# A change to a kernel

A Trainium2 kernel in Tile. Each change is traced through the code before it is run; then its result is given, and at the end why.

## The inputs

From the reference program:

~~~python
kernel_name = 'mk_hybrid_d2_jaxref_r8_0173d2'
~~~

The reference program's inputs, by name, type and shape:

~~~text
L0_attn_a_u: float32 [8, 512, 128]
L0_attn_a_a_params: float32 [64]
L0_attn_a_B_w: float32 [128, 128]
L0_attn_a_C_w: float32 [128, 128]
L0_attn_a_D: float32 [128]
L0_attn_b_Wq: float32 [4, 128, 128]
L0_attn_b_bq: float32 [4, 128]
L0_attn_b_Wk: float32 [4, 128, 128]
L0_attn_b_bk: float32 [4, 128]
L0_attn_b_Wv: float32 [4, 128, 128]
L0_attn_b_bv: float32 [4, 128]
L0_attn_b_Wo: float32 [4, 128, 128]
L0_attn_b_bo: float32 [4, 128]
L0_attn_b_W1: float32 [4, 128, 512]
L0_attn_b_b1: float32 [4, 512]
L0_attn_b_W2: float32 [4, 512, 128]
L0_attn_b_b2: float32 [4, 128]
L0_attn_b_ln1_s: float32 [4, 128]
L0_attn_b_ln1_b: float32 [4, 128]
L0_attn_b_ln2_s: float32 [4, 128]
L0_attn_b_ln2_b: float32 [4, 128]
L0_attn_b_lnf_s: float32 [128]
L0_attn_b_lnf_b: float32 [128]
L0_ffn_W1: float32 [512, 128]
L0_ffn_b1: float32 [512]
L0_ffn_W2: float32 [128, 512]
L0_ffn_b2: float32 [128]
L0_ffn_scale: float32 []
L1_attn_a_ln1_g: float32 [128]
L1_attn_a_ln1_b: float32 [128]
L1_attn_a_Wqkv: float32 [128, 384]
L1_attn_a_bqkv: float32 [384]
L1_attn_a_Wo: float32 [128, 128]
L1_attn_a_bo: float32 [128]
L1_attn_a_ln2_g: float32 [128]
L1_attn_a_ln2_b: float32 [128]
L1_attn_a_W1: float32 [128, 512]
L1_attn_a_b1: float32 [512]
L1_attn_a_W2: float32 [512, 128]
L1_attn_a_b2: float32 [128]
L1_attn_b_up_w: float32 [256, 128]
L1_attn_b_gate_w: float32 [256, 128]
L1_attn_b_conv_w: float32 [256, 4]
L1_attn_b_conv_b: float32 [256]
L1_attn_b_q_w: float32 [64, 256]
L1_attn_b_k_w: float32 [64, 256]
L1_attn_b_g_w: float32 [64, 256]
L1_attn_b_g_b: float32 [64]
L1_attn_b_tau_w: float32 [64, 256]
L1_attn_b_tau_b: float32 [64]
L1_attn_b_ig_w1: float32 [16, 256]
L1_attn_b_ig_w2: float32 [256, 16]
L1_attn_b_ig_b2: float32 [256]
L1_attn_b_residual_weight: float32 [256]
L1_attn_b_norm_weight: float32 [256]
L1_attn_b_down_w: float32 [128, 256]
L1_ffn_norm_scale: float32 [128]
L1_ffn_w_router: float32 [8, 128]
L1_ffn_w_up: float32 [8, 704, 128]
L1_ffn_w_down: float32 [8, 128, 352]
~~~

## The kernel

This version passes the check below. Parts that the changes do not touch are left out, as marked.

~~~python
import math
from contextlib import ExitStack
import numpy as np
import concourse.bass as bass
import concourse.tile as tile
from concourse import mybir
from concourse._compat import with_exitstack
F32 = mybir.dt.float32
I32 = mybir.dt.int32
AF = mybir.ActivationFunctionType
ALU = mybir.AluOpType
AX = mybir.AxisListType
PSUM = bass.MemoryType.PSUM
P = 128
B = 8
S = 512
D = 128
NT = S // P
PHASES = ("rotate", "lora", "encoder", "lora", "causal", "moe", "gated", "moe")
def braid(steps, width=2, lag=4):
    steps, live = iter(steps), []
    more = True
    while more or live:
        if more and len(live) < width and (not live or live[-1][1] >= lag):
            new = next(steps, None)
            more = new is not None
            if more:
                live.append([new, 0])
        for one in list(live):
            one[1] += 1
            if next(one[0], one) is one:
                live.remove(one)
class Net:
    def __init__(self, ctx, tc, drams, offsets):
        self.tc, self.nc = tc, tc.nc
        self.drams, self.offsets = drams, offsets
        self.const = ctx.enter_context(tc.tile_pool(name="const", bufs=1))
        self.small = ctx.enter_context(tc.tile_pool(name="small", bufs=4))
        self.work = ctx.enter_context(tc.tile_pool(name="work", bufs=2))
        self.psum = ctx.enter_context(tc.tile_pool(name="psum", bufs=2, space=PSUM))
        self.turn = 0
        self.x = self.const.tile([P, B * NT, D], F32, name="x")
        self.packs = {}
    def ps(self, shape, tag="a"):
        return self.psum.tile(shape, F32, tag=tag, name=f"ps_{tag}", bufs={"a": 4, "b": 2, "c": 2}[tag])
    def load(self, name, pool=None, queue=None, parts=1, rows=None):
        dram = self.drams[name]
        n = dram.shape[1]
        if rows:
            dram = dram.to_broadcast([rows, n])
        t = (pool or self.const).tile([dram.shape[0], n], dram.dtype, name=f"w_{name}")
        step = -(-n // parts)
        for at in range(0, n, step):
            (queue or self.nc.sync).dma_start(t[:, at : at + step], dram[:, at : at + step])
        fields = {}
        for key, (at, shape) in self.offsets[name].items():
            v = t[:, at : at + math.prod(shape)]
            if len(shape) == 2:
                v = v.rearrange("p (a b) -> p a b", b=shape[1])
            elif len(shape) == 3:
                v = v.rearrange("p (a b c) -> p a b c", b=shape[1], c=shape[2])
            fields[key] = v
        self.packs[name] = fields
        return fields
    def evac(self, out, in_):
        self.turn += 1
        if self.turn % 2:
            self.nc.scalar.copy(out, in_)
        else:
            self.nc.vector.tensor_copy(out, in_)
    def rsqrt(self, out, in_, n, eps, scale=1.0):
        nc = self.nc
        v = self.small.tile([P, n], F32, name="rs_v")
        nc.vector.tensor_scalar(v, in_, scale, eps, ALU.mult, ALU.add)
        nc.gpsimd.tensor_tensor(out, v, self.mhalf[:, :n], ALU.pow)
    def norm(self, src, dst, n=NT):
        nc = self.nc
        st = self.small.tile([P, n, 6], F32, name="ln_st")
        mv = self.small.tile([P, n, 2], F32, name="ln_mv")
        rs = self.small.tile([P, n], F32, name="ln_rs")
# ... lines 81 to 84 left out
        for t in range(n):
            nc.vector.tensor_scalar(
                dst[:, t, :], src[:, t, :], mv[:, t, 0:1], rs[:, t : t + 1], ALU.subtract, ALU.mult
            )
    def flip(self, src, dst, scale=None, bias=None, tag="b"):
        nc = self.nc
        pt = self.ps([P, NT, P], tag)
        for t in range(NT):
            nc.tensor.transpose(pt[:, t, :], src[:, t, :], self.ident)
        flat = pt.rearrange("p t d -> p (t d)")
        if scale is None:
            self.evac(dst, flat)
        elif bias is None:
            nc.scalar.activation(dst, flat, AF.Copy, scale=scale)
        else:
            nc.scalar.activation(dst, flat, AF.Identity, scale=scale, bias=bias)
    def xb(self, b):
        return self.x[:, b * NT : (b + 1) * NT, :]
    def zin(self, b):
        z = self.work.tile([P, NT, D], F32, name="z")
        self.norm(self.xb(b), z)
        return z
    def add_bias(self, x, bias):
        self.nc.gpsimd.tensor_tensor(x, x, bias[:, None, :].to_broadcast([P, NT, D]), ALU.add)
    def add_x(self, b, what):
        self.nc.vector.tensor_tensor(self.xb(b), self.xb(b), what, ALU.add)
def rotate_block(k):
# ... lines 112 to 114 left out
    with tc.tile_pool(name="rot", bufs=1) as pool, tc.tile_pool(name="rot_t", bufs=2) as tmp:
        h = pool.tile([P, B, S], F32, name="h")
        zt = pool.tile([P, B, S], F32, name="zt_all")
# ... lines 118 to 123 left out
        cs = pool.tile([P, lv], F32, name="cs")
        sn = pool.tile([P, lv], F32, name="sn")
        t = pool.tile([P, 6], F32, name="eig")
# ... lines 127 to 135 left out
        sq = pool.tile([P, 2 * lv], F32, name="eig_sq")
# ... lines 137 to 144 left out
        ra = pool.tile([P, lv, P], F32, name="ra")
        rb = pool.tile([P, lv, P], F32, name="rb")
        wt = pool.tile([P, lv, P], F32, name="wt")
        for i in range(lv):
            c0, s0 = cs[:, i : i + 1], sn[:, i : i + 1]
            u = tmp.tile([P, P], F32, name="u")
            v = tmp.tile([P, P], F32, name="v")
# ... lines 152 to 155 left out
        for at in range(0, lv, 4):
# ... lines 157 to 160 left out
            nc.vector.tensor_scalar(wt[:, at : at + n, :], pw, 1.0 / P, None, ALU.mult)
        def level(i, first, count):
            d = 1 << i
            seqs = min(max(1, S // count), B // 2)
            for b in range(0, B, seqs):
                to = h[:, b : b + seqs, first : first + (count - 1) * 2 * d + 1 : 2 * d]
                of = h[:, b : b + seqs, first - d : first - d + (count - 1) * 2 * d + 1 : 2 * d]
                ph = k.ps([P, seqs, count])
                nc.tensor.matmul(ph, wt[:, i, :], of, start=True, stop=True)
                nc.vector.tensor_tensor(to, to, ph, ALU.add)
# ... lines 171 to 174 left out
        dg = pool.tile([P, P], F32, name="dg")
        nc.vector.tensor_scalar(dg, k.ident, k.col["D"], None, ALU.mult)
# ... lines 177 to 183 left out
def lora_block(k):
    nc, tc = k.nc, k.tc
    w = k.packs["f"]
    with tc.tile_pool(name="lora", bufs=2) as pool:
        def steps(b):
# ... lines 189 to 191 left out
            zt = k.work.tile([P, S], F32, name="zt")
# ... lines 193 to 196 left out
            left = pool.tile([4, 2, D], F32, name="left")
            nc.vector.tensor_scalar(left, pt[:, 0:2, :], k.col["scale"][0:4, :], None, ALU.mult)
            e1 = pool.tile([4, 4, D], F32, name="e1")
            e2 = pool.tile([4, 4, 4, 32], F32, name="e2")
# ... lines 201 to 211 left out
            w1 = pool.tile([P, 512], F32, name="w1e")
            w2 = pool.tile([P, 4, D], F32, name="w2e")
# ... lines 214 to 229 left out
        braid((steps(b) for b in range(B)), lag=2)
def mlp_up(k, pool, ht, w1, b1, func):
    nc = k.nc
    g = pool.tile([P, 4, S], F32, name="mlp_g")
    for c in range(4):
        ph = k.ps([P, S])
        nc.tensor.matmul(ph, w1[:, c * P : (c + 1) * P], ht, start=True, stop=True)
        nc.scalar.activation(g[:, c, :], ph, func, bias=b1[:, c : c + 1])
    return g
def mlp_down(k, g, w2):
    nc = k.nc
    py = k.ps([P, NT, D], "c")
    for t in range(NT):
        for c in range(4):
            nc.tensor.matmul(
                py[:, t, :], g[:, c, t * P : (t + 1) * P], w2[:, c, :], start=(c == 0), stop=(c == 3)
            )
    return py
def project(k, at, w, bias=None, tag="c"):
    nc = k.nc
    py = k.ps([P, NT, D], tag)
    for t in range(NT):
        nc.tensor.matmul(py[:, t, :], at[:, t * P : (t + 1) * P], w, start=True, stop=bias is None)
        if bias is not None:
            nc.tensor.matmul(py[:, t, :], k.ones, bias[0:1], start=False, stop=True)
    return py
def encoder_block(k):
    nc, tc = k.nc, k.tc
    w = k.packs["e"]
    col, row = k.col, k.row
    H, DK, L = 16, 8, 4
    with tc.tile_pool(name="enc1", bufs=1) as one, tc.tile_pool(name="enc", bufs=2) as pool:
        xe = one.tile([P, B * NT, D], F32, name="xe")
        bq1 = one.tile([P, L], F32, name="bq1")
# ... lines 264 to 269 left out
        def steps(l, b):
# ... lines 271 to 274 left out
            hn = k.work.tile([P, NT, D], F32, name="hn")
# ... lines 276 to 278 left out
            ht = k.work.tile([P, S], F32, name="zt")
# ... lines 280 to 283 left out
            qm = pool.tile([P, S], F32, name="qm")
            nc.vector.tensor_scalar(qm, pq, col["e_bq"][:, l : l + 1], 0.0, ALU.add, ALU.min)
            nc.scalar.activation(qm, qm, AF.Exp)
            qp = pool.tile([P, S], F32, name="qp")
            nc.vector.scalar_tensor_tensor(qp, pq, bq1[:, l : l + 1], qm, ALU.add, ALU.max)
            kp = pool.tile([P, NT, D], F32, name="kp")
            vx = pool.tile([P, NT, D + 1], F32, name="vx")
            nc.gpsimd.memset(vx[:, :, D : D + 1], 1.0)
            for u in range(2):
# ... lines 293 to 297 left out
                km = pool.tile([P, 2, D], F32, name="km")
# ... lines 299 to 308 left out
            kv = pool.tile([P, D + H], F32, name="kv")
            nc.vector.tensor_tensor(kv[:, 0:D], pkv[:, 0:D], w["block8"], ALU.mult)
            ks = k.small.tile([P, 1], F32, name="ks")
# ... lines 312 to 314 left out
            at = pool.tile([P, NT, D], F32, name="at")
            for u in range(2):
# ... lines 317 to 320 left out
                den = k.small.tile([P, 2, H], F32, name="den")
# ... lines 322 to 331 left out
            att = pool.tile([P, S], F32, name="att")
# ... lines 333 to 336 left out
            hn = k.work.tile([P, NT, D], F32, name="hn")
# ... lines 338 to 340 left out
            ht = k.work.tile([P, S], F32, name="zt")
# ... lines 342 to 346 left out
        braid((steps(l, b) for l in range(L) for b in range(B)), lag=5)
        sc, bi = k.lnf[:, 0:1, :], k.lnf[:, 1:2, :]
        for b in range(B):
            y = k.work.tile([P, NT, D], F32, name="z")
# ... lines 351 to 354 left out
def causal_block(k):
    nc, tc = k.nc, k.tc
    w = k.packs["l"]
    col, row = k.col, k.row
    H, DK = 16, 8
    with tc.tile_pool(name="cau", bufs=2) as pool, tc.tile_pool(name="cau4", bufs=4) as ahead:
        for b in range(B):
            z = k.zin(b)
            hn = k.work.tile([P, NT, D], F32, name="hn")
            k.norm(z, hn)
            ht = k.work.tile([P, S], F32, name="zt")
            k.flip(hn, ht, col["l_ln1s"], col["l_ln1b"])
            rot = []
            for i, (cos, sin) in enumerate((("cosq", "sinq"), ("cosk", "sink"))):
# ... lines 369 to 371 left out
                ra = pool.tile([P, S], F32, name="ra")
                rb = pool.tile([P, S], F32, name="rb")
# ... lines 374 to 376 left out
                r = pool.tile([P, S], F32, name=f"rot{i}")
# ... lines 378 to 380 left out
            qm = pool.tile([P, 4, S], F32, name="qm4")
# ... lines 382 to 384 left out
            v = pool.tile([P, NT, D], F32, name="vtok")
            k.evac(v, pv)
            o = pool.tile([P, NT, D], F32, name="o")
            dens, pos = {}, {}
            def scores(t, h):
                nk = (t + 1) * P
                if h == 0:
                    dens[t] = k.small.tile([P, H], F32, name="sden")
# ... lines 393 to 398 left out
                sm = ahead.tile([P, S], F32, name="sm")
                least = k.small.tile([P, 1], F32, name="least")
# ... lines 401 to 410 left out
                pr = ahead.tile([P, S], F32, name="pr")
# ... lines 412 to 415 left out
            def turn(t, h, pr):
                pt = k.ps([P, NT, P], "b")
                for u in range(t + 1):
                    nc.tensor.transpose(pt[:, u, :], pr[:, u * P : (u + 1) * P], k.ident)
                prt = ahead.tile([P, NT, P], F32, name="prt")
                k.evac(prt[:, 0 : t + 1, :], pt[:, 0 : t + 1, :])
                return prt
            def values(t, h, prt):
# ... lines 424 to 431 left out
                if h == H - 1:
                    nc.vector.reciprocal(dens[t], dens[t])
                    nc.vector.tensor_tensor(
                        o[:, t, :].rearrange("p (h d) -> p h d", d=DK),
                        pos[t].rearrange("p (h d) -> p h d", d=DK),
                        dens[t][:, :, None].to_broadcast([P, H, DK]),
                        ALU.mult,
                    )
            waiting, turned = [], []
            for t in range(NT):
                for h in range(H):
                    waiting.append((t, h, scores(t, h)))
                    if len(waiting) > 3:
                        one = waiting.pop(0)
                        turned.append((*one[:2], turn(*one)))
                    if len(turned) > 1:
                        values(*turned.pop(0))
            for one in waiting:
                turned.append((*one[:2], turn(*one)))
                values(*turned.pop(0))
            for one in turned:
                values(*one)
            ot = pool.tile([P, S], F32, name="ot")
            k.flip(o, ot)
            pp = project(k, ot, w["wo"])
            k.add_bias(z, row["l_bo"])
            nc.vector.tensor_tensor(z, z, pp, ALU.add)
            k.add_x(b, z)
            hn = k.work.tile([P, NT, D], F32, name="hn")
            k.norm(z, hn)
            ht = k.work.tile([P, S], F32, name="zt")
            k.flip(hn, ht, col["l_ln2s"], col["l_ln2b"])
            k.add_bias(k.xb(b), row["l_b2"])
            g = mlp_up(k, pool, ht, w["w1"], col["l_b1"], AF.Gelu)
            k.add_x(b, mlp_down(k, g, w["w2"]))
def moe_block(k, out=None):
    nc, tc = k.nc, k.tc
    w = k.packs["m"]
    E, HID = 8, 352
    BIG = 1.0e30
    with tc.tile_pool(name="moe", bufs=2) as pool, tc.tile_pool(name="moe3", bufs=3) as p3:
        for b in range(B):
            z = k.zin(b)
            k.add_x(b, z)
            ss = k.small.tile([P, NT], F32, name="m_ss")
            rs = k.small.tile([P, NT], F32, name="m_rs")
            hn = k.work.tile([P, NT, D], F32, name="hn")
            for t in range(NT):
                nc.scalar.activation(hn[:, t, :], z[:, t, :], AF.Square, accum_out=ss[:, t : t + 1])
            k.rsqrt(rs, ss, NT, 1e-6, 1.0 / D)
            xn = pool.tile([P, NT, D], F32, name="xn")
            for t in range(NT):
                nc.vector.tensor_scalar(xn[:, t, :], z[:, t, :], rs[:, t : t + 1], None, ALU.mult)
            xt = k.work.tile([P, S], F32, name="zt")
            k.flip(xn, xt, k.col["m_ns"])
            ps = k.ps([P, NT, E], "b")
            for t in range(NT):
                nc.tensor.matmul(ps[:, t, :], xt[:, t * P : (t + 1) * P], w["wr"], start=True, stop=True)
            r = pool.tile([P, 8, NT, E], F32, name="rt")
            s, e, key, hot1, s2, hot2, c = (r[:, i] for i in range(7))
            m = k.small.tile([P, 6, NT], F32, name="rm")
            def wide(i):
                return m[:, i, :, None].to_broadcast([P, NT, E])
            rev = w["rev"][:, None, :].to_broadcast([P, NT, E])
            nc.vector.tensor_copy(s, ps)
            nc.vector.tensor_reduce(m[:, 0, :], s, AX.X, ALU.max)
            nc.vector.tensor_tensor(e, s, wide(0), ALU.subtract)
            nc.scalar.activation(e, e, AF.Exp)
            nc.vector.tensor_reduce(m[:, 1, :], e, AX.X, ALU.add)
            nc.vector.reciprocal(m[:, 2, :], m[:, 1, :])
            nc.vector.tensor_tensor(key, s, wide(0), ALU.is_equal)
            nc.vector.tensor_tensor(key, key, rev, ALU.mult)
            nc.vector.tensor_reduce(m[:, 3, :], key, AX.X, ALU.max)
            nc.vector.tensor_tensor(hot1, key, wide(3), ALU.is_equal)
            nc.vector.scalar_tensor_tensor(s2, hot1, -BIG, s, ALU.mult, ALU.add)
            nc.vector.tensor_reduce(m[:, 4, :], s2, AX.X, ALU.max)
            nc.vector.tensor_tensor(key, s2, wide(4), ALU.is_equal)
            nc.vector.tensor_tensor(key, key, rev, ALU.mult)
            nc.vector.tensor_reduce(m[:, 5, :], key, AX.X, ALU.max)
            nc.vector.tensor_tensor(hot2, key, wide(5), ALU.is_equal)
            nc.vector.tensor_tensor(hot1, hot1, hot2, ALU.add)
            nc.vector.tensor_tensor(e, e, hot1, ALU.mult)
            nc.vector.tensor_tensor(c, e, wide(2), ALU.mult)
            pc = k.ps([E, NT, P], "b")
            for t in range(NT):
                nc.tensor.transpose(pc[:, t, :], c[:, t, :], k.ident)
            ct = pool.tile([E, S], F32, name="ct")
            nc.scalar.copy(ct, pc.rearrange("p t d -> p (t d)"))
            py = k.ps([P, S], "c")
            for ex in range(E):
                pb = k.ps([P, S], "b")
                nc.tensor.matmul(pb, w["row8"][0:E, ex, :], ct, start=True, stop=True)
                xc = p3.tile([P, S], F32, name="xc")
                nc.vector.tensor_tensor(xc, xt, pb, ALU.mult)
                for q in range(3):
                    n = min(P, HID - q * P)
                    pg, pv = k.ps([P, S]), k.ps([P, S])
                    g0 = HID + q * P
                    nc.tensor.matmul(pg[0:n], w["up"][:, ex, g0 : g0 + n], xt, start=True, stop=True)
                    nc.tensor.matmul(pv[0:n], w["up"][:, ex, q * P : q * P + n], xc, start=True, stop=True)
                    g = p3.tile([P, S], F32, name="g")
                    nc.scalar.activation(g[0:n], pg[0:n], AF.Silu)
                    nc.vector.tensor_tensor(g[0:n], g[0:n], pv[0:n], ALU.mult)
                    nc.tensor.matmul(
                        py,
                        w["down"][0:n, ex * 3 + q, :],
                        g[0:n],
                        start=(ex == 0 and q == 0),
                        stop=(ex == E - 1 and q == 2),
                    )
            y = pool.tile([P, NT, P], F32, name="y")
            k.evac(y.rearrange("p t d -> p (t d)"), py)
            pt = k.ps([P, NT, P], "b")
            for t in range(NT):
                nc.tensor.transpose(pt[:, t, :], y[:, t, :], k.ident)
            k.add_x(b, pt)
            if out is not None:
                nc.sync.dma_start(out[b].rearrange("(t p) d -> p t d", p=P), k.xb(b))
def gated_block(k):
    nc, tc = k.nc, k.tc
    w = k.packs["g"]
    masks = k.packs["i"]
    col = k.col
    DI, K, C = 256, 64, 64
    NC = S // C
    with tc.tile_pool(name="gla1", bufs=1) as one, tc.tile_pool(name="gla", bufs=2) as pool:
        down = one.tile([P, 2, D], F32, name="down_n")
        for c in range(2):
            nc.vector.tensor_scalar(down[:, c, :], w["down"][:, c, :], col["g_nw"][:, c : c + 1], None, ALU.mult)
        low = [one.tile([17, S], F32, name=f"low{i}") for i in range(2)]
        for t in low:
            nc.gpsimd.memset(t, 1.0)
        ones = one.tile([P, 1], F32, name="ones_col")
        nc.gpsimd.memset(ones, 1.0)
        for pair in range(B // 2):
            zts, shs, sgs = [], [], []
            vt = pool.tile([P, NC, DI], F32, name="vt", bufs=1)
            for hb in range(2):
                b = 2 * pair + hb
                z = k.zin(b)
                zt = pool.tile([P, S], F32, name="gzt")
                k.flip(z, zt)
                xp = pool.tile([P, 2, S + 3], F32, name="xp")
                sh = pool.tile([P, 2, S], F32, name="sh")
                sg = pool.tile([P, 2, S], F32, name="sg")
                nc.gpsimd.memset(xp[:, :, 0:3], 0.0)
                for c in range(2):
                    px, pg = k.ps([P, S]), k.ps([P, S])
                    nc.tensor.matmul(px, w["up"][:, c * P : (c + 1) * P], zt, start=True, stop=True)
                    nc.tensor.matmul(pg, w["gate"][:, c * P : (c + 1) * P], zt, start=True, stop=True)
                    nc.scalar.copy(xp[:, c, 3:], px)
                    nc.scalar.activation(sg[:, c, :], pg, AF.Silu)
                    cw = col["g_cw"]
                    nc.vector.tensor_scalar(
# ... lines 586 to 604 left out
            for c in range(0, NC, 2):
# ... lines 606 to 610 left out
                        nc.tensor.matmul(px[rows, j, :], zts[hb][:, at], w["up"], start=True, stop=True)
                        nc.tensor.matmul(pi[rows, j, :], low[hb][:, at], w["ig2"][0:17, :], start=True, stop=True)
                gi = pool.tile([P, 2, DI], F32, name="gi")
                nc.scalar.activation(gi, pi, AF.Sigmoid)
                nc.vector.tensor_tensor(vt[:, c : c + 2, :], gi, px, ALU.mult)
            def keyed(i, tag):
                pk = k.ps([P, S], tag)
                for hb in range(2):
                    for c in range(2):
                        nc.tensor.matmul(
                            pk[64 * hb : 64 * hb + 64, :],
                            w["qkgt"][:, c * 4 + i, :],
                            shs[hb][:, c, :],
                            start=(c == 0),
                            stop=(c == 1),
                        )
                return pk
            def tmp(name):
                return pool.tile([P, S], F32, name=name, bufs=1)
# ... lines 630 to 671 left out
            acc = pool.tile([P, NC, C], F32, name="acc")
            ea, xl = None, None
            for lev in range(7):
                if lev:
                    n = 1 << (lev - 1)
                    ea, xl = pool.tile([P, S], F32, name="ea"), pool.tile([P, S], F32, name="xl")
                    def halves(t):
                        return t.rearrange("p (m h n) -> p m h n", h=2, n=n)
# ... lines 680 to 710 left out
            eb = k.small.tile([P, NC], F32, name="eb")
# ... lines 712 to 719 left out
            kt = pool.tile([P, NC, K], F32, name="kt")
            k.evac(kt, pd)
            st = pool.tile([P, NC, DI], F32, name="st", bufs=1)
# ... lines 723 to 733 left out
            for hb in range(2):
                b = 2 * pair + hb
                rows = slice(64 * hb, 64 * hb + 64)
                xg = pool.tile([P, 2, S], F32, name="xg")
                x2 = pool.tile([P, 2, S], F32, name="x2")
                for vc in range(2):
                    vs = slice(vc * P, (vc + 1) * P)
                    po = k.ps([P, S])
                    for c in range(NC):
                        at = slice(c * C, (c + 1) * C)
                        nc.tensor.matmul(po[:, at], vt[rows, c, vs], acc[rows, c, :], start=True, stop=(c == 0))
                        if c:
                            nc.tensor.matmul(po[:, at], st[rows, c, vs], qe[rows, at], start=False, stop=True)
                    nc.vector.scalar_tensor_tensor(
                        xg[:, vc, :], shs[hb][:, vc, :], col["g_rw"][:, vc : vc + 1], po, ALU.mult, ALU.add
                    )
                    nc.vector.tensor_tensor(xg[:, vc, :], xg[:, vc, :], sgs[hb][:, vc, :], ALU.mult)
                    nc.scalar.activation(x2[:, vc, :], xg[:, vc, :], AF.Square)
                py, pz = k.ps([P, NT, D], "c"), k.ps([P, NT], "b")
                for t in range(NT):
                    at = slice(t * P, (t + 1) * P)
                    for vc in range(2):
                        nc.tensor.matmul(
                            py[:, t, :], xg[:, vc, at], down[:, vc, :], start=(vc == 0), stop=(vc == 1)
                        )
                    for vc in range(2):
# ... lines 760 to 762 left out
                rs = k.small.tile([P, NT], F32, name="g_rs")
                k.rsqrt(rs, pz, NT, 1e-5, 1.0 / DI)
                for t in range(NT):
                    xt = k.x[:, b * NT + t, :]
                    nc.vector.scalar_tensor_tensor(xt, py[:, t, :], rs[:, t : t + 1], xt, ALU.mult, ALU.add)
@with_exitstack
def net_kernel(ctx: ExitStack, tc: tile.TileContext, drams, offsets, out, phases=PHASES):
    nc = tc.nc
    k = Net(ctx, tc, drams, offsets)
    for b in range(B):
        nc.sync.dma_start(k.xb(b), drams["u"][b].rearrange("(t p) d -> p t d", p=P))
    k.ident = k.load("ident", queue=nc.scalar)["ident"]
    k.col = k.load("col", queue=nc.scalar)
    k.mhalf = k.const.tile([P, 8], F32, name="mhalf")
    nc.gpsimd.memset(k.mhalf, -0.5)
    k.ones = k.const.tile([1, P], F32, name="ones_row")
    nc.gpsimd.memset(k.ones, 1.0)
    k.lnf = k.const.tile([P, 2, D], F32, name="lnf")
    nc.gpsimd.dma_start(k.lnf.rearrange("p a d -> p (a d)"), drams["lnf"].to_broadcast([P, 2 * D]))
    k.load("g")
    k.load("i")
    own = []
    for block, name in (("causal", "l"), ("lora", "f"), ("encoder", "e"), ("rotate", "a")):
        pool = ctx.enter_context(ExitStack())
        own.append((block, name, pool, pool.enter_context(tc.tile_pool(name=f"w_{name}", bufs=1))))
    k.load("a", own[3][3], nc.scalar)
    k.load("f", own[1][3], nc.scalar)
    k.row = k.load("row", own[0][3], nc.gpsimd, rows=P)
    k.load("e", own[2][3], parts=2)
    k.load("l", own[0][3], parts=2)
    k.load("m", parts=2)
    blocks = dict(
# ... lines 795 to 797 left out
        causal=causal_block,
        moe=moe_block,
        gated=gated_block,
    )
    for i, name in enumerate(phases):
        last = i == len(phases) - 1
        while own and own[-1][0] not in phases[i:]:
            own.pop()[2].close()
        if last and name == "moe":
            moe_block(k, out)
        else:
            blocks[name](k)
            if last:
                for b in range(B):
                    nc.sync.dma_start(out[b].rearrange("(t p) d -> p t d", p=P), k.xb(b))
class Pack:
    def __init__(self, rows, dtype=np.float32):
        self.rows, self.dtype = rows, dtype
        self.parts, self.offsets, self.at = [], {}, 0
    def add(self, name, a):
        a = np.asarray(a)
        assert a.dtype == self.dtype and a.shape[0] <= self.rows, (name, a.dtype, a.shape)
        flat = a.reshape(a.shape[0], -1)
        if a.shape[0] < self.rows:
            flat = np.concatenate([flat, np.zeros((self.rows - a.shape[0], flat.shape[1]), self.dtype)])
        self.parts.append(flat)
        self.offsets[name] = (self.at, tuple(a.shape[1:]))
        self.at += flat.shape[1]
    def array(self):
        return np.ascontiguousarray(np.concatenate(self.parts, axis=1))
def _constants():
    f = np.float32
    c = {}
    i = np.arange(P)
    ang = 2.0 * np.pi * ((i[:, None] * i[None, :]) % P) / P
    c["cos"], c["sin"] = np.cos(ang).astype(f), np.sin(ang).astype(f)
    pick = np.zeros((P, 4, 4), f)
    for j in range(4):
# ... lines 836 to 839 left out
    c["pick"] = pick
    half = D // 2
    freq = np.exp(np.arange(half, dtype=f) * f(-math.log(10000.0) / (half - 1))).astype(f)
    pos = ((np.arange(S, dtype=f) + f(1.0))[:, None] * freq[None, :]).astype(f).astype(np.float64)
    pos = np.concatenate([np.sin(pos), np.cos(pos)], axis=-1).astype(f)
    c["pos"] = pos.reshape(NT, P, D).transpose(1, 0, 2)
    c["block8"] = (i[:, None] // 8 == i[None, :] // 8).astype(f)
    c["heads"] = (i[:, None] // 8 == np.arange(16)[None, :]).astype(f)
    inv = (f(1.0) / f(10000.0) ** (np.arange(0, 8, 2, dtype=f) / f(8))).astype(f)
    fr = (np.arange(S, dtype=f)[:, None] * inv[None, :]).astype(f).astype(np.float64)
    cos, sin = np.cos(fr).T[i % 4], np.sin(fr).T[i % 4]
    sign = np.where(i % 8 < 4, -1.0, 1.0)[:, None]
    c["cosk"], c["sink"] = cos.astype(f), (sin * sign).astype(f)
    c["cosq"], c["sinq"] = (-cos / math.sqrt(8)).astype(f), (-sin * sign / math.sqrt(8)).astype(f)
    c["every4"] = ((i[:, None] // 8) % 4 == np.arange(4)[None, :]).astype(f)
    later = np.zeros((P, S), f)
    later[:, S - P :] = np.where(i[None, :] > i[:, None], f(1e30), f(0.0))
    c["later"] = later
    c["rev"] = np.broadcast_to(np.arange(8, 0, -1).astype(f), (P, 8))
    c["row8"] = np.repeat(np.eye(8, dtype=f)[:, :, None], P, axis=2)
    c["two64"] = (i[:, None] // 64 == i[None, :] // 64).astype(f)
    c["within"] = np.broadcast_to((np.arange(S) % 64 != 0).astype(f), (P, S))
    j, t = (i % 64)[:, None], np.arange(64)[None, :]
    part = [j == t]
    for n in (1, 2, 4, 8, 16, 32):
        part.append((j // (2 * n) == t // (2 * n)) & (j % (2 * n) < n) & (t % (2 * n) >= n))
    c["part"] = np.stack(part, axis=1).astype(np.int32)
    c["ident"] = np.eye(P, dtype=f)
    return c
def _layout(inp):
    c = _constants()
    x = {name: np.asarray(a) for name, a in inp.items()}
    ae, be, fe = (lambda n: x["L0_attn_a_" + n]), (lambda n: x["L0_attn_b_" + n]), (lambda n: x["L0_ffn_" + n])
    la, lb, lf = (lambda n: x["L1_attn_a_" + n]), (lambda n: x["L1_attn_b_" + n]), (lambda n: x["L1_ffn_" + n])
    zeros = lambda *s: np.zeros(s, np.float32)
    ident = Pack(P)
    ident.add("ident", c["ident"])
    a = Pack(P)
    a.add("cos", c["cos"])
    a.add("sin", c["sin"])
    a.add("bw", ae("B_w").T)
    a.add("cw", ae("C_w").T)
    a.add("a", np.concatenate([zeros(1), ae("a_params")[:63], zeros(64)])[:, None])
    f = Pack(P)
    f.add("w1", fe("W1").T)
    f.add("w2", fe("W2").T.reshape(4, P, D).transpose(1, 0, 2))
    f.add("pick", c["pick"])
    e = Pack(P)
    e.add("pos", c["pos"])
    e.add("block8", c["block8"])
    e.add("heads", c["heads"])
    e.add("wq", be("Wq").transpose(1, 0, 2))
    e.add("wkv", np.concatenate([be("Wk"), be("Wv")], axis=2).transpose(1, 0, 2))
    e.add("wo", be("Wo").transpose(1, 0, 2))
    e.add("w1", be("W1").transpose(1, 0, 2))
    e.add("w2", be("W2").reshape(4, 4, P, D).transpose(2, 0, 1, 3))
    swap = np.arange(P).reshape(16, 2, 4)[:, ::-1, :].reshape(P)
    wqkv, bqkv = la("Wqkv"), la("bqkv")
    l = Pack(P)
    wq, wk = wqkv[:, 0:D], wqkv[:, D : 2 * D]
    bq, bk = bqkv[0:D], bqkv[D : 2 * D]
    l.add("wqk", np.stack([wq, wq[:, swap], wk, wk[:, swap]], axis=1))
    l.add("wv", wqkv[:, 2 * D :])
    l.add("wo", la("Wo"))
    l.add("w1", la("W1"))
    l.add("w2", la("W2").reshape(4, P, D).transpose(1, 0, 2))
    for name in ("cosq", "sinq", "cosk", "sink", "every4", "later"):
        l.add(name, c[name])
    m = Pack(P)
    m.add("wr", lf("w_router").T)
    m.add("rev", c["rev"])
    m.add("row8", c["row8"])
    m.add("up", lf("w_up").transpose(2, 0, 1))
    down = np.concatenate([lf("w_down").transpose(0, 2, 1), zeros(8, 32, D)], axis=1)
    m.add("down", down.reshape(24, P, D).transpose(1, 0, 2))
    g = Pack(P)
    g.add("up", lb("up_w").T)
    g.add("gate", lb("gate_w").T)
    qkgt = np.stack([lb("q_w"), lb("k_w"), lb("g_w"), lb("tau_w")])
    g.add("qkgt", qkgt.transpose(2, 0, 1).reshape(2, P, 4, 64).transpose(1, 0, 2, 3).reshape(P, 8, 64))
    g.add("ig1", lb("ig_w1").T.reshape(2, P, 16).transpose(1, 0, 2))
    g.add("ig2", np.concatenate([lb("ig_w2").T, lb("ig_b2")[None, :]], axis=0))
    g.add("down", lb("down_w").T.reshape(2, P, D).transpose(1, 0, 2))
    g.add("two64", c["two64"])
    g.add("within", c["within"])
    i = Pack(P, np.int32)
    i.add("part", c["part"])
    col = Pack(P)
    col.add("D", ae("D")[:, None])
    col.add("scale", np.broadcast_to(fe("scale").reshape(1, 1), (P, 1)))
    col.add("f_b1", fe("b1").reshape(4, P).T)
    col.add("e_bq", be("bq").T)
    for n, key in (("e_ln1s", "ln1_s"), ("e_ln1b", "ln1_b"), ("e_ln2s", "ln2_s"), ("e_ln2b", "ln2_b")):
        col.add(n, be(key).T)
    col.add("e_b1", be("b1").reshape(4, 4, P).transpose(2, 0, 1))
    for n, key in (("l_ln1s", "ln1_g"), ("l_ln1b", "ln1_b"), ("l_ln2s", "ln2_g"), ("l_ln2b", "ln2_b")):
        col.add(n, la(key)[:, None])
    col.add("l_bqk", np.stack([bq, bq[swap], bk, bk[swap]], axis=1))
    col.add("l_b1", la("b1").reshape(4, P).T)
    col.add("m_ns", lf("norm_scale")[:, None])
    col.add("g_cw", lb("conv_w").reshape(2, P, 4).transpose(1, 0, 2))
    col.add("g_cb", lb("conv_b").reshape(2, P).T)
    col.add("g_gb", np.concatenate([lb("g_b"), lb("g_b")])[:, None])
    col.add("g_tb", np.concatenate([lb("tau_b"), lb("tau_b")])[:, None])
    col.add("g_rw", lb("residual_weight").reshape(2, P).T)
    col.add("g_nw", lb("norm_weight").reshape(2, P).T)
    row = Pack(1)
    row.add("f_b2", fe("b2")[None])
    row.add("e_bkv", np.concatenate([be("bk"), be("bv")], axis=1)[None])
    row.add("e_bo", be("bo")[None])
    row.add("e_b2", be("b2")[None])
    row.add("l_bv", bqkv[None, 2 * D :])
    row.add("l_bo", la("bo")[None])
    row.add("l_b2", la("b2")[None])
    packs = dict(ident=ident, a=a, f=f, e=e, l=l, m=m, g=g, i=i, col=col, row=row)
    arrays = {n: p.array() for n, p in packs.items()}
    arrays["u"] = np.ascontiguousarray(ae("u"))
    arrays["lnf"] = np.ascontiguousarray(np.concatenate([be("lnf_s"), be("lnf_b")])[None])
    return arrays, {n: p.offsets for n, p in packs.items()}
def kernel(**inputs):
# ... lines 960 to 964 left out
    for name, a in laid.items():
        arrays[f"in_{name}_dram"] = a
        drams[name] = nc.dram_tensor(f"in_{name}_dram", a.shape, mybir.dt.from_np(a.dtype), kind="ExternalInput").ap()
    out = nc.dram_tensor("out_0_dram", (B, S, D), F32, kind="ExternalOutput").ap()
# ... lines 969 to 973 left out
~~~

## The check

Each version is built for the chip and then run in the instruction-level simulator with its race detector on. The run must end, and the outputs must be finite and agree with the reference within bounds. A version can fail by a data race, a semaphore race, a deadlock, NaN or inf, wrong values, a read of memory that it has not written, or a refusal by the build. The simulator fills memory that was never written with NaN and refuses most reads of bytes that still belong to an earlier tile. Tile gives a tile its slot at its first write; tiles of one tag take their slots in the order in which the code first writes them, while other ready work may be reordered; a deadlock over slots is found when the kernel is built.

## Change 1, to the kernel above

~~~diff
--- before.py
+++ after.py
@@ -16,6 +16,8 @@
 S = 512
 D = 128
 NT = S // P
+HALVES = 2
+TILES = (2 * B * S // HALVES + 8 * (P - 1)) // P
 PHASES = ("rotate", "lora", "encoder", "lora", "causal", "moe", "gated", "moe")
 def braid(steps, width=2, lag=4):
     steps, live = iter(steps), []
@@ -467,38 +469,43 @@
 def moe_block(k, out=None):
     nc, tc = k.nc, k.tc
     w = k.packs["m"]
-    E, HID = 8, 352
+    E, HID, ROW = 8, 352, 1088
     BIG = 1.0e30
-    with tc.tile_pool(name="moe", bufs=2) as pool, tc.tile_pool(name="moe3", bufs=3) as p3:
-        for b in range(B):
-            z = k.zin(b)
-            k.add_x(b, z)
-            ss = k.small.tile([P, NT], F32, name="m_ss")
-            rs = k.small.tile([P, NT], F32, name="m_rs")
-            hn = k.work.tile([P, NT, D], F32, name="hn")
-            for t in range(NT):
-                nc.scalar.activation(hn[:, t, :], z[:, t, :], AF.Square, accum_out=ss[:, t : t + 1])
-            k.rsqrt(rs, ss, NT, 1e-6, 1.0 / D)
-            xn = pool.tile([P, NT, D], F32, name="xn")
-            for t in range(NT):
-                nc.vector.tensor_scalar(xn[:, t, :], z[:, t, :], rs[:, t : t + 1], None, ALU.mult)
-            xt = k.work.tile([P, S], F32, name="zt")
-            k.flip(xn, xt, k.col["m_ns"])
-            ps = k.ps([P, NT, E], "b")
-            for t in range(NT):
-                nc.tensor.matmul(ps[:, t, :], xt[:, t * P : (t + 1) * P], w["wr"], start=True, stop=True)
-            r = pool.tile([P, 8, NT, E], F32, name="rt")
-            s, e, key, hot1, s2, hot2, c = (r[:, i] for i in range(7))
-            m = k.small.tile([P, 6, NT], F32, name="rm")
+    seqs = B // HALVES
+    n = seqs * NT
+    with ExitStack() as stack:
+        pool = stack.enter_context(tc.tile_pool(name="moe", bufs=2))
+        p3 = stack.enter_context(tc.tile_pool(name="moe3", bufs=3))
+        def route(half):
+            xs = k.slots_in[half]
+            xn = pool.tile([P, n, D], F32, name="xn")
+            ps = k.ps([P, n, E], "b")
+            for q in range(seqs):
+                b = half * seqs + q
+                z = k.zin(b)
+                k.add_x(b, z)
+                ss = k.small.tile([P, NT], F32, name="m_ss")
+                rs = k.small.tile([P, NT], F32, name="m_rs")
+                sq = k.work.tile([P, NT, D], F32, name="hn")
+                for t in range(NT):
+                    nc.scalar.activation(sq[:, t, :], z[:, t, :], AF.Square, accum_out=ss[:, t : t + 1])
+                k.rsqrt(rs, ss, NT, 1e-6, 1.0 / D)
+                for t in range(NT):
+                    nc.vector.tensor_scalar(xn[:, q * NT + t, :], z[:, t, :], rs[:, t : t + 1], None, ALU.mult)
+                xt = k.work.tile([P, S], F32, name="zt")
+                k.flip(xn[:, q * NT : (q + 1) * NT, :], xt, k.col["m_ns"], tag="c")
+                for t in range(NT):
+                    nc.tensor.matmul(
+                        ps[:, q * NT + t, :], xt[:, t * P : (t + 1) * P], w["wr"], start=True, stop=True
+                    )
+            r = pool.tile([P, 8, n, E], F32, name="rt")
+            s, e, key, hot1, s2, hot2, hot, at = (r[:, i] for i in range(8))
+            m = k.small.tile([P, 8, n], F32, name="rm")
             def wide(i):
-                return m[:, i, :, None].to_broadcast([P, NT, E])
-            rev = w["rev"][:, None, :].to_broadcast([P, NT, E])
+                return m[:, i, :, None].to_broadcast([P, n, E])
+            rev = w["rev"][:, None, :].to_broadcast([P, n, E])
             nc.vector.tensor_copy(s, ps)
             nc.vector.tensor_reduce(m[:, 0, :], s, AX.X, ALU.max)
-            nc.vector.tensor_tensor(e, s, wide(0), ALU.subtract)
-            nc.scalar.activation(e, e, AF.Exp)
-            nc.vector.tensor_reduce(m[:, 1, :], e, AX.X, ALU.add)
-            nc.vector.reciprocal(m[:, 2, :], m[:, 1, :])
             nc.vector.tensor_tensor(key, s, wide(0), ALU.is_equal)
             nc.vector.tensor_tensor(key, key, rev, ALU.mult)
             nc.vector.tensor_reduce(m[:, 3, :], key, AX.X, ALU.max)
@@ -509,44 +516,151 @@
             nc.vector.tensor_tensor(key, key, rev, ALU.mult)
             nc.vector.tensor_reduce(m[:, 5, :], key, AX.X, ALU.max)
             nc.vector.tensor_tensor(hot2, key, wide(5), ALU.is_equal)
-            nc.vector.tensor_tensor(hot1, hot1, hot2, ALU.add)
-            nc.vector.tensor_tensor(e, e, hot1, ALU.mult)
-            nc.vector.tensor_tensor(c, e, wide(2), ALU.mult)
-            pc = k.ps([E, NT, P], "b")
-            for t in range(NT):
-                nc.tensor.transpose(pc[:, t, :], c[:, t, :], k.ident)
-            ct = pool.tile([E, S], F32, name="ct")
-            nc.scalar.copy(ct, pc.rearrange("p t d -> p (t d)"))
-            py = k.ps([P, S], "c")
-            for ex in range(E):
-                pb = k.ps([P, S], "b")
-                nc.tensor.matmul(pb, w["row8"][0:E, ex, :], ct, start=True, stop=True)
-                xc = p3.tile([P, S], F32, name="xc")
-                nc.vector.tensor_tensor(xc, xt, pb, ALU.mult)
-                for q in range(3):
-                    n = min(P, HID - q * P)
-                    pg, pv = k.ps([P, S]), k.ps([P, S])
-                    g0 = HID + q * P
-                    nc.tensor.matmul(pg[0:n], w["up"][:, ex, g0 : g0 + n], xt, start=True, stop=True)
-                    nc.tensor.matmul(pv[0:n], w["up"][:, ex, q * P : q * P + n], xc, start=True, stop=True)
-                    g = p3.tile([P, S], F32, name="g")
-                    nc.scalar.activation(g[0:n], pg[0:n], AF.Silu)
-                    nc.vector.tensor_tensor(g[0:n], g[0:n], pv[0:n], ALU.mult)
-                    nc.tensor.matmul(
-                        py,
-                        w["down"][0:n, ex * 3 + q, :],
-                        g[0:n],
-                        start=(ex == 0 and q == 0),
-                        stop=(ex == E - 1 and q == 2),
+            nc.vector.tensor_tensor(hot, hot1, hot2, ALU.add)
+            flat = hot.rearrange("p t e -> p (t e)")
+            pre, tot = k.ps([P, n, E], "c"), k.ps([P, n, E], "c")
+            nc.tensor.matmul(pre, w["before"], flat, start=True, stop=True)
+            nc.tensor.matmul(tot, k.all1, flat, start=True, stop=True)
+            by = pool.tile([P, 3, E, n], F32, name="rby")
+            num, run, res = (by[:, i] for i in range(3))
+            nc.vector.tensor_copy(num, tot.rearrange("p t e -> p e t"))
+            nc.vector.memset(res, 1.0)
+            nc.vector.memset(res[:, :, 0:1], 0.0)
+            nc.vector.tensor_tensor_scan(
+                run.rearrange("p e t -> p (e t)"),
+                res.rearrange("p e t -> p (e t)"),
+                num.rearrange("p e t -> p (e t)"),
+                0.0,
+                ALU.mult,
+                ALU.add,
+            )
+            q = k.small.tile([P, 4, E], F32, name="rq")
+            full = pool.tile([P, E, n], F32, name="rfull")
+            steps = w["iota"][:, None, 0:n].to_broadcast([P, E, n])
+            nc.vector.tensor_scalar(q[:, 3, :], run[:, :, n - 1], 1.0 / P, None, ALU.mult)
+            nc.vector.tensor_tensor(full, q[:, 3, :, None].to_broadcast([P, E, n]), steps, ALU.is_gt)
+            nc.vector.tensor_reduce(q[:, 0, :], full, AX.X, ALU.add)
+            nc.vector.tensor_tensor_scan(q[:, 1, :], k.all1[:, 0:E], q[:, 0, :], 0.0, ALU.mult, ALU.add)
+            nc.vector.tensor_tensor(q[:, 2, :], q[:, 1, :], q[:, 0, :], ALU.subtract)
+            nc.vector.tensor_tensor(run, run, num, ALU.subtract)
+            nc.vector.scalar_tensor_tensor(
+                at,
+                q[:, 2, None, :].to_broadcast([P, n, E]),
+                float(P),
+                run.rearrange("p e t -> p t e"),
+                ALU.mult,
+                ALU.add,
+            )
+            nc.vector.tensor_tensor(at, at, pre, ALU.add)
+            pos = pool.tile([P, 2, n], I32, name="rpos")
+            for i, h in enumerate((hot1, hot2)):
+                nc.vector.tensor_tensor(key, h, at, ALU.mult)
+                nc.vector.tensor_reduce(m[:, 6 + i, :], key, AX.X, ALU.add)
+            nc.vector.tensor_copy(pos, m[:, 6:8, :])
+            last = []
+            for t in range(n):
+                for i in range(2):
+                    made = nc.gpsimd.indirect_dma_start(
+                        out=xs,
+                        out_offset=bass.IndirectOffsetOnAxis(ap=pos[:, i, t : t + 1], axis=0),
+                        in_=xn[:, t, :],
+                        in_offset=None,
                     )
-            y = pool.tile([P, NT, P], F32, name="y")
-            k.evac(y.rearrange("p t d -> p (t d)"), py)
-            pt = k.ps([P, NT, P], "b")
-            for t in range(NT):
-                nc.tensor.transpose(pt[:, t, :], y[:, t, :], k.ident)
-            k.add_x(b, pt)
-            if out is not None:
-                nc.sync.dma_start(out[b].rearrange("(t p) d -> p t d", p=P), k.xb(b))
+                    last.append(made)
+            own = pool.tile([1, TILES, E], F32, name="rown")
+            ex = pool.tile([1, TILES], F32, name="rex")
+            off = pool.tile([1, TILES], I32, name="roff")
+            nc.vector.tensor_tensor(
+                own,
+                w["iota"][0:1, 0:TILES, None].to_broadcast([1, TILES, E]),
+                q[0:1, 1, None, :].to_broadcast([1, TILES, E]),
+                ALU.is_ge,
+            )
+            nc.vector.tensor_reduce(ex, own, AX.X, ALU.add)
+            nc.vector.tensor_scalar(ex, ex, float(E - 1), float(ROW), ALU.min, ALU.mult)
+            nc.vector.tensor_copy(off, ex)
+            c = pool.tile([P, 2, n], F32, name="rc")
+            nc.vector.tensor_tensor(e, s, wide(0), ALU.subtract)
+            nc.scalar.activation(e, e, AF.Exp)
+            nc.vector.tensor_reduce(m[:, 1, :], e, AX.X, ALU.add)
+            nc.vector.reciprocal(m[:, 2, :], m[:, 1, :])
+            nc.vector.tensor_tensor(e, e, wide(2), ALU.mult)
+            for i, h in enumerate((hot1, hot2)):
+                nc.vector.tensor_tensor(key, h, e, ALU.mult)
+                nc.vector.tensor_reduce(c[:, i, :], key, AX.X, ALU.add)
+            return pos, c, off
+        def experts(half, off):
+            xs, ys = k.slots_in[half], k.slots_out[half]
+            for first in range(0, TILES, 4):
+                m = min(4, TILES - first)
+                rows = slice(first * P, (first + m) * P)
+                xr = p3.tile([P, 4, D], F32, name="xr")
+                nc.sync.dma_start(xr[:, 0:m, :], xs[rows].rearrange("(t p) d -> p t d", p=P))
+                pt = k.ps([P, 4, P], "b")
+                for j in range(m):
+                    nc.tensor.transpose(pt[:, j, :], xr[:, j, :], k.ident)
+                xt = p3.tile([P, 4, P], F32, name="xt")
+                nc.scalar.activation(xt[:, 0:m, :], pt[:, 0:m, :], AF.Copy, scale=k.col["m_ns"])
+                yr = p3.tile([P, 4, D], F32, name="yr")
+                for j in range(m):
+                    i = first + j
+                    o = nc.values_load(
+                        off[0:1, i : i + 1],
+                        engines=[mybir.EngineType.PE],
+                        min_val=0,
+                        max_val=(E - 1) * ROW,
+                        skip_runtime_bounds_check_because="clamped where it is made",
+                    )
+                    pv, pg = k.ps([P, HID]), k.ps([P, HID])
+                    nc.tensor.matmul(pg, xt[:, j, :], w["experts"][:, bass.ds(o + HID, HID)], start=True, stop=True)
+                    nc.tensor.matmul(pv, xt[:, j, :], w["experts"][:, bass.ds(o, HID)], start=True, stop=True)
+                    g = p3.tile([P, HID], F32, name="g")
+                    nc.scalar.activation(g, pg, AF.Silu)
+                    nc.vector.tensor_tensor(g, g, pv, ALU.mult)
+                    pt = k.ps([P, 3, P], "b")
+                    gt = p3.tile([P, 3, P], F32, name="gt")
+                    for q in range(3):
+                        r = min(P, HID - q * P)
+                        nc.tensor.transpose(pt[0:r, q, :], g[:, q * P : q * P + r], k.ident)
+                    nc.vector.tensor_copy(gt[:, 0:2, :], pt[:, 0:2, :])
+                    nc.vector.tensor_copy(gt[0 : HID - 2 * P, 2, :], pt[0 : HID - 2 * P, 2, :])
+                    py = k.ps([P, D], "c")
+                    for q in range(3):
+                        r = min(P, HID - q * P)
+                        nc.tensor.matmul(
+                            py,
+                            gt[0:r, q, :],
+                            w["experts"][0:r, bass.ds(o + 2 * HID + q * D, D)],
+                            start=(q == 0),
+                            stop=(q == 2),
+                        )
+                    nc.scalar.copy(yr[:, j, :], py)
+                nc.sync.dma_start(ys[rows].rearrange("(t p) d -> p t d", p=P), yr[:, 0:m, :])
+        def combine(half, pos, c):
+            ys = k.slots_out[half]
+            for q in range(seqs):
+                b = half * seqs + q
+                for t in range(NT):
+                    xt = k.x[:, b * NT + t, :]
+                    for i in range(2):
+                        at = q * NT + t
+                        y = p3.tile([P, D], F32, name="y", bufs=8)
+                        nc.gpsimd.indirect_dma_start(
+                            out=y,
+                            out_offset=None,
+                            in_=ys,
+                            in_offset=bass.IndirectOffsetOnAxis(ap=pos[:, i, at : at + 1], axis=0),
+                        )
+                        nc.vector.scalar_tensor_tensor(xt, y, c[:, i, at : at + 1], xt, ALU.mult, ALU.add)
+                if out is not None:
+                    nc.sync.dma_start(out[b].rearrange("(t p) d -> p t d", p=P), k.xb(b))
+        routed = [route(0)]
+        for half in range(HALVES):
+            pos, c, off = routed[half]
+            if half + 1 < HALVES:
+                routed.append(route(half + 1))
+            experts(half, off)
+            combine(half, pos, c)
 def gated_block(k):
     nc, tc = k.nc, k.tc
     w = k.packs["g"]
@@ -779,6 +893,14 @@
     nc.gpsimd.memset(k.ones, 1.0)
     k.lnf = k.const.tile([P, 2, D], F32, name="lnf")
     nc.gpsimd.dma_start(k.lnf.rearrange("p a d -> p (a d)"), drams["lnf"].to_broadcast([P, 2 * D]))
+    k.all1 = k.const.tile([P, P], F32, name="all1")
+    nc.gpsimd.memset(k.all1, 1.0)
+    k.slots_in = [tc.dram_tile([TILES * P, D], F32, name=f"slots_in{i}") for i in range(HALVES)]
+    k.slots_out = [tc.dram_tile([TILES * P, D], F32, name=f"slots_out{i}") for i in range(HALVES)]
+    zero = k.const.tile([P, D], F32, name="zero")
+    nc.gpsimd.memset(zero, 0.0)
+    for t in k.slots_in:
+        nc.gpsimd.dma_start(t.rearrange("(t p) d -> p t d", p=P), zero[:, None, :].to_broadcast([P, TILES, D]))
     k.load("g")
     k.load("i")
     own = []
@@ -856,7 +978,8 @@
     later[:, S - P :] = np.where(i[None, :] > i[:, None], f(1e30), f(0.0))
     c["later"] = later
     c["rev"] = np.broadcast_to(np.arange(8, 0, -1).astype(f), (P, 8))
-    c["row8"] = np.repeat(np.eye(8, dtype=f)[:, :, None], P, axis=2)
+    c["before"] = (i[:, None] < i[None, :]).astype(f)
+    c["iota"] = np.broadcast_to(np.arange(64).astype(f), (P, 64))
     c["two64"] = (i[:, None] // 64 == i[None, :] // 64).astype(f)
     c["within"] = np.broadcast_to((np.arange(S) % 64 != 0).astype(f), (P, S))
     j, t = (i % 64)[:, None], np.arange(64)[None, :]
@@ -908,10 +1031,12 @@
     m = Pack(P)
     m.add("wr", lf("w_router").T)
     m.add("rev", c["rev"])
-    m.add("row8", c["row8"])
-    m.add("up", lf("w_up").transpose(2, 0, 1))
+    m.add("before", c["before"])
+    m.add("iota", c["iota"])
     down = np.concatenate([lf("w_down").transpose(0, 2, 1), zeros(8, 32, D)], axis=1)
-    m.add("down", down.reshape(24, P, D).transpose(1, 0, 2))
+    down = down.reshape(8, 3, P, D).transpose(0, 2, 1, 3).reshape(8, P, 3 * D)
+    experts = np.concatenate([lf("w_up").transpose(0, 2, 1), down], axis=2)
+    m.add("experts", experts.transpose(1, 0, 2).reshape(P, 8 * 1088))
     g = Pack(P)
     g.add("up", lb("up_w").T)
     g.add("gate", lb("gate_w").T)
~~~

### Trace

1. Hunks in order.
 - Module: `HALVES = 2`, `TILES`.
 - `moe_block`, routing: one router tile per half (4 sequences, n = 16). `xn`, `rt`, `rm` grow; `flip` moves to tag "c". New `rby`, `rq`, `rfull`, `rpos`, `rown`, `rex`, `roff`, `rc`; 32 scatters per half to `slots_in`.
 - `experts`: reads `slots_in` in groups of four tiles, loads a PE register per tile, slices `w["experts"]` with it, writes `slots_out`.
 - `combine`: gathers rows and adds them to `k.x`.
 - `net_kernel`: `all1`, `zero`, four DRAM tiles, zero fill.
 - `_constants`/`_layout`: `row8`, `up`, `down` leave; `before`, `iota`, `experts` arrive.

2. Is `TILES` large enough? 2·8·512/2 = 4096 assignments; (4096 + 8·127)//128 = 5112//128 = 39. The sum of eight ceilings is at most (4096 + 1016)/128, so 39 bounds it. Rows per buffer: 4992.

3. Are slot positions distinct? `pre` is `before`.T @ flat with before[k, m] = k < m: chosen tokens in earlier partitions of column t. `tot` with all ones gives the column total in every partition. `num` is reordered to (e, t); `res` is 1 except 0 at t = 0, so the scan restarts at each expert. For counts 3, 5, 2, run is 3, 8, 10; `run - num` gives 0, 3, 8. Adding `pre` and 128 times the starting tile gives a distinct rank for each assignment.

4. Tile counts: `run[:, :, n-1]/128` is compared with 0..15 by `is_gt`. Count 0 gives 0, 128 gives 1, 129 gives 2, 2048 gives 16. Can an expert exceed 2048? `hot1` is taken down by -1e30 before `hot2` is found, so each of 2048 tokens counts once per expert. `q[:, 1]` is the inclusive sum, `q[:, 2]` the exclusive one. All integers stay far below 2^24, where the Trainium skill's VectorE page calls fp32 arithmetic exact, and the int32 conversion receives whole numbers.

5. Expert of a tile: `own` counts experts whose inclusive end is at or before the tile number. With ends 4, 9, ..., tile 3 gives 0, tile 4 gives 1. An unused last tile gives 8, clamped to 7. Offsets run 0 to 7616; the widest slice ends at 7616 + 704 + 256 + 128 = 8704, exactly the pack's width.

6. Pack layout: `w_up` transposed is [8, 128, 704], values first and gates at 352, as the old `g0 = HID + q * P` had it. `down` padded to 384 rows becomes (8, 128, 3·128) with row p of block q being hidden unit 128q + p. Concatenation gives 1088 columns. `experts[0:r, o + 704 + 128q ...]` is that block. The offsets key has one dimension, so the view stays flat. `before` is 128 wide and `iota` 64; slices of 16 and 39 fit. The only printed use of `row8`, `up` and `down` from pack m was the removed code; `w["up"]` and `w["down"]` in `gated_block` are pack g.

7. Matmul shapes: `pg`, `pv` are [128 tokens, 352], 1408 bytes, inside one 2 KiB bank. `g` transposes give 128, 128 and 96 rows; the copies to `gt` take two full blocks and 96 rows of the third, so no unwritten row is read. `py` sums r = 128, 128, 96 with start at q = 0 and stop at 2; nothing else opens a group in that bank between. Operands start at partition 0. The last group has m = 3 and every use is cut to `0:m`.

8. Is the routing weight still applied correctly? Previously it scaled the value input; down projection is linear in value, so scaling the result in `combine` agrees. `e` is exponent times reciprocal of the sum over all eight, as before; `hot1` and `hot2` pick it into `c`, with the same i as `pos`. The norm scale `m_ns` is applied after the transpose, features on partitions.

9. Is anything read before written? Padding rows in `slots_in` come from the zero fill; in the second moe they may hold earlier finite rows, which no `pos` names afterwards. `experts` writes all 39 tiles of `slots_out` before `combine` gathers. `rt` slots e and at are written before use. `k.all1` is set in `net_kernel` before the blocks.

10. Are DRAM accesses ordered? Zero fill, scatters, the SP read, the SP store and gathers all name the same DRAM tiles (`out=xs`, `xs[rows]`, `ys[rows]`, `in_=ys`). These are Tile tiles, whose write-read and write-write dependencies get semaphores; the Trainium skill's DMA page says that for a DMA that reads what an earlier DMA wrote the same queue is not a substitute and a completion wait is needed. The scatters name the full `xs`, so every later row read overlaps them. `last` is collected and unused; does ordering rest on it? No wait was derived from it, and tracked tile accesses cover the chain. The second moe's scatter likewise follows the first moe's reads.

11. Scatter duplicates: the DMA page requires unique indices within one DMA. Step 3 shows them distinct across both i as well.

12. PSUM slots. Tag "b": `ps` is held over four flips, which use "c", so no flip competes with it; router, expert input and `g` transposes follow in order. Tag "c": `pre` and `tot` occupy both slots; `tot` frees after `num`, `pre` after `at`, neither release needing another "c" tile. Tag "a": four slots, two per expert tile. No cycle.

13. SBUF slots: two routes per block against `bufs=2` in `moe`, so `rpos`, `rc`, `roff` of half 0 survive route(1). `y` has eight slots, each freed by its add. The p3 names `xr`, `xt`, `yr`, `g`, `gt` are released in program order.

14. Space. Pack m falls from 9744 to 8912 floats, 3328 bytes saved; `all1` and `zero` take 1024, `rm` grows 416·4 = 1664, `rq` takes 512: 3200 together. So the persistent total does not grow. The moe pools grow to roughly 63 KiB, but run after the four own weight pools have closed; with about 80 KiB resident that is well under 208 KiB.

15. Engine legality: scatter and gather are on GpSimd from SBUF and DRAM, no PSUM. Each VectorE operation has at most one PSUM input. The PE register comes from int32 `off` in SBUF, and the load follows the vector write as a tile read. The Trainium skill does not say how many registers PE has; each value serves only its own tile. Whether `tc.dram_tile` and `values_load` accept these arguments is builder behaviour not printed; nothing printed contradicts it.

16. Weighing: no fault was found. The riskiest access is the SP read of `xs[rows]` after 32 indirect scatters; it is closed by `out=xs`, which names the whole tracked tile. The remaining doubt lies in the builder's handling of indirect DMAs and registers. The forecast is a pass.

Verdict before the run: it passes the check (chance of passing: 75 in 100).

### Result

The version passed the check.

## Why change 1 passed

A near version produced NaN or inf:

~~~text
NonfiniteError: slots_in0_90 has 4480 nan elements, 6.8359375%
~~~

From that version to this one:

~~~diff
--- before.py
+++ after.py
@@ -898,4 +898,8 @@
     k.slots_in = [tc.dram_tile([TILES * P, D], F32, name=f"slots_in{i}") for i in range(HALVES)]
     k.slots_out = [tc.dram_tile([TILES * P, D], F32, name=f"slots_out{i}") for i in range(HALVES)]
+    zero = k.const.tile([P, D], F32, name="zero")
+    nc.gpsimd.memset(zero, 0.0)
+    for t in k.slots_in:
+        nc.gpsimd.dma_start(t.rearrange("(t p) d -> p t d", p=P), zero[:, None, :].to_broadcast([P, TILES, D]))
     k.load("g")
     k.load("i")
~~~

The weak place is the padding in `slots_in`. Each half places 2·4·512 = 4096 distinct rows in a buffer of 39·128 = 4992, because each expert starts on a tile boundary. In each routing 896 rows are therefore not scattered to, yet `experts` reads every row: `xs[rows]` goes in groups of four tiles, nine groups of 512 rows and one of 384.

The lines that keep this right are `nc.gpsimd.memset(zero, 0.0)` and the loop that DMAs `zero` into each tile of `k.slots_in`. Every byte is finite before the first scatter, and the fill and the scatters name the same Tile tensor, so Tile orders them.

The near version differs only by those lines. Its message reports 4480 NaN elements, 6.8359375%, so the inspected access held 65536 elements: 512 rows of 128, one four-tile read. 4480/128 = 35 whole rows that no scatter wrote. The message names only the tensor, but the one read of `slots_in` in the code is the `nc.sync.dma_start` into `xr`.

The deciding rule, that never-written memory is NaN, comes from the check's statement and the message. `pos` never names padding rows, so `combine` does not gather them. What the unfilled version does on a chip is not run.

The trace in hindsight. The forecast was right. Step 9 decided it: padding rows "come from the zero fill", which is what the near version lacks. Step 5 is false in "exactly the pack's width": 8704 is the width of the `experts` field, 8·1088, while the pack is 8 + 8 + 128 + 64 + 8704 = 8912, as step 14 has it; the bound still holds. Step 16 ranks the read after the scatters as riskiest and cites `out=xs`; the near run failed on a read of `slots_in`, which that line alone makes, but for want of the fill and not for want of ordering. The pass settles step 15's doubt that the builder accepts `tc.dram_tile`, `values_load` and the PE registers, and that the simulator accepts the ordering in step 10.

To carry over. When a kernel scatters rows into a padded buffer and then reads whole tiles of it, count the rows that the scatter cannot reach and find the line that writes them before the first read.
